# Scheduling of the attention slot loop: ScalarE value-reorder pieces, and the TensorE waits around the PV and normaliser transposes in the shared output bank

A Trainium2 kernel in raw Bass, reviewed for correctness before it was run.

## The reference

~~~python
import numpy as np
import jax
import jax.numpy as jnp
def _softmax(x, axis=-1):
    return jax.nn.softmax(x, axis=axis)
def _gelu(x):
    return jax.nn.gelu(x, approximate=True)
def _silu(x):
    return jax.nn.silu(x)
def _sigmoid(x):
    return jax.nn.sigmoid(x)
def _layernorm(x, axis=-1, eps=1e-05):
    m = jnp.mean(x, axis=axis, keepdims=True)
    v = jnp.var(x, axis=axis, keepdims=True)
    return (x - m) / jnp.sqrt(v + eps)
def _scatter_add(tgt, idx, src, axis=0):
    return tgt.at[idx].add(src)
def _segment_sum(src, seg, n):
    return jax.ops.segment_sum(src, seg, n)
kernel_name = 'mk_cond_resid_d4_seqx_r8_71c83c'
def setup_inputs(seed: int=0):
    np.random.seed(seed)
    _w = jnp.asarray
    def _rec_inputs():
        import jax
        import jax.numpy as jnp
        _rk = jax.random.key(seed)
        x = -7.109e-05 + 0.9999 * jax.random.normal(jax.random.fold_in(_rk, 1), (128, 32, 256), jnp.float32)
        _lenS = 32 - jax.random.randint(jax.random.fold_in(_rk, 7), (128,), 0, max(1, 32 // 4) + 1, jnp.int32)
        _lenS2 = 32 - jax.random.randint(jax.random.fold_in(_rk, 8), (128,), 0, max(1, 32 // 4) + 1, jnp.int32)
        itok_B_1_198 = jax.random.randint(jax.random.fold_in(_rk, 11), (128,), 1, 199, jnp.int32)
        itok_Bx257_0_4111 = jax.random.randint(jax.random.fold_in(_rk, 12), (128, 257), 0, 514, jnp.int32)
        itok_B_37_3939 = jax.random.randint(jax.random.fold_in(_rk, 13), (128,), 37, 3940, jnp.int32)
        itok_B_0_7 = jax.random.randint(jax.random.fold_in(_rk, 14), (128,), 0, 8, jnp.int32)
        itok_B_0_6 = jax.random.randint(jax.random.fold_in(_rk, 15), (128,), 0, 7, jnp.int32)
        return (x, itok_B_1_198, itok_Bx257_0_4111, itok_B_37_3939, itok_B_0_7, itok_B_0_6)
    x, itok_B_1_198, itok_Bx257_0_4111, itok_B_37_3939, itok_B_0_7, itok_B_0_6 = _rec_inputs()
    def _L0_cond_setup():
        import jax, jax.numpy as jnp
        import numpy as np
        B, C, T = (128, 32, 256)
        S, D = (200, 32)
        key = jax.random.key(seed)
        k1, k2, k3 = jax.random.split(key, 3)
        x = jax.random.normal(k1, (B, C, T), dtype=jnp.float32)
        conditions = jax.random.randint(k2, (B,), 0, S, dtype=jnp.int64)
        weights = jax.random.normal(k3, (S, C, D), dtype=jnp.float32) / jnp.sqrt(jnp.float32(C))
        return {'x': x, 'conditions': conditions, 'weights': weights}
    _L0_cond_all = _L0_cond_setup()
    _L0_cond_in = {k: v for k, v in _L0_cond_all.items() if k in ('weights',)}
    del _L0_cond_all
    def _L1_cond_setup():
        import jax, jax.numpy as jnp
        import numpy as np
        H, G, HD = (8, 4, 32)
        GSZ = H // G
        BLOCK = 16
        WINDOW = 128
        SCALE = 256.0 ** (-0.5)
        EPS = 1e-06
        THETA = 10000.0
        B, T, D = (16, 4, 256)
        NBLK = 257
        def _rms(x, scale):
            var = jnp.mean(x * x, axis=-1, keepdims=True)
            return x * jax.lax.rsqrt(var + EPS) * (1.0 + scale)
        def _rope(x, pos):
            half = HD // 2
            inv = 1.0 / THETA ** (jnp.arange(half, dtype=jnp.float32) / half)
            ang = pos[:, :, None].astype(jnp.float32) * inv
            cos = jnp.cos(ang)[:, None, :, :]
            sin = jnp.sin(ang)[:, None, :, :]
            x1, x2 = (x[..., :half], x[..., half:])
            return jnp.concatenate([x1 * cos - x2 * sin, x2 * cos + x1 * sin], axis=-1)
        key = jax.random.key(seed)
        ks = jax.random.split(key, 10)
        inv_d = 1.0 / np.sqrt(D)
        return {'x': jax.random.normal(ks[0], (B, T, D), jnp.float32), 'Wq': jax.random.normal(ks[1], (H * HD, D), jnp.float32) * inv_d, 'Wk': jax.random.normal(ks[2], (G * HD, D), jnp.float32) * inv_d, 'Wv': jax.random.normal(ks[3], (G * HD, D), jnp.float32) * inv_d, 'Wo': jax.random.normal(ks[4], (D, H * HD), jnp.float32) * inv_d, 'q_norm_scale': jax.random.normal(ks[5], (HD,), jnp.float32) * 0.02, 'k_norm_scale': jax.random.normal(ks[6], (HD,), jnp.float32) * 0.02, 'k_blocks': jax.random.normal(ks[7], (B * NBLK, G, BLOCK, HD), jnp.float32), 'v_blocks': jax.random.normal(ks[8], (B * NBLK, G, BLOCK, HD), jnp.float32), 'block_tables': jnp.arange(B * NBLK, dtype=jnp.int32).reshape(B, NBLK), 'kv_lens': jax.random.randint(ks[9], (B,), 0, 512, dtype=jnp.int32)}
    _L1_cond_all = _L1_cond_setup()
    _L1_cond_in = {k: v for k, v in _L1_cond_all.items() if k in ('Wq', 'Wk', 'Wv', 'Wo', 'q_norm_scale', 'k_norm_scale', 'k_blocks', 'v_blocks')}
    del _L1_cond_all
    def _L2_cond_setup():
        import jax, jax.numpy as jnp
        import numpy as np
        B, C, D, T, N_SUBJECTS = (128, 32, 32, 256, 8)
        key = jax.random.key(seed)
        kx, ks, kw = jax.random.split(key, 3)
        x = jax.random.normal(kx, (B, C, T), dtype=jnp.float32)
        subjects = jax.random.randint(ks, (B,), 0, N_SUBJECTS, dtype=jnp.int64)
        weights = jax.random.normal(kw, (N_SUBJECTS, C, D), dtype=jnp.float32) * (1.0 / C ** 0.5)
        return {'x': x, 'subjects': subjects, 'weights': weights}
    _L2_cond_all = _L2_cond_setup()
    _L2_cond_in = {k: v for k, v in _L2_cond_all.items() if k in ('weights',)}
    del _L2_cond_all
    def _L3_cond_setup():
        import jax, jax.numpy as jnp
        import numpy as np
        B, T, D_IN, D_OUT = (16, 256, 256, 256)
        N_ADAPTERS, RANK = (8, 16)
        key = jax.random.key(seed)
        k_x, k_w, k_a, k_b, k_s, k_idx = jax.random.split(key, 6)
        x = jax.random.normal(k_x, (B, T, D_IN), dtype=jnp.float32)
        W = jax.random.normal(k_w, (D_OUT, D_IN), dtype=jnp.float32) * (1.0 / np.sqrt(D_IN))
        A = jax.random.normal(k_a, (N_ADAPTERS, RANK, D_IN), dtype=jnp.float32) * 0.02
        Bm = jax.random.normal(k_b, (N_ADAPTERS, D_OUT, RANK), dtype=jnp.float32) * 0.02
        scalings = jnp.ones((N_ADAPTERS,), dtype=jnp.float32)
        adapter_idx = jax.random.randint(k_idx, (B,), 0, N_ADAPTERS, dtype=jnp.int32)
        return {'x': x, 'W': W, 'A': A, 'Bm': Bm, 'scalings': scalings, 'adapter_idx': adapter_idx}
    _L3_cond_all = _L3_cond_setup()
    _L3_cond_in = {k: v for k, v in _L3_cond_all.items() if k in ('W', 'A', 'Bm', 'scalings')}
    del _L3_cond_all
    return {'x': x, 'itok_B_1_198': itok_B_1_198, 'itok_Bx257_0_4111': itok_Bx257_0_4111, 'itok_B_37_3939': itok_B_37_3939, 'itok_B_0_7': itok_B_0_7, 'itok_B_0_6': itok_B_0_6, 'L0_cond_weights': _L0_cond_in['weights'], 'L1_cond_Wq': _L1_cond_in['Wq'], 'L1_cond_Wk': _L1_cond_in['Wk'], 'L1_cond_Wv': _L1_cond_in['Wv'], 'L1_cond_Wo': _L1_cond_in['Wo'], 'L1_cond_q_norm_scale': _L1_cond_in['q_norm_scale'], 'L1_cond_k_norm_scale': _L1_cond_in['k_norm_scale'], 'L1_cond_k_blocks': _L1_cond_in['k_blocks'], 'L1_cond_v_blocks': _L1_cond_in['v_blocks'], 'L2_cond_weights': _L2_cond_in['weights'], 'L3_cond_W': _L3_cond_in['W'], 'L3_cond_A': _L3_cond_in['A'], 'L3_cond_Bm': _L3_cond_in['Bm'], 'L3_cond_scalings': _L3_cond_in['scalings']}
def reference(x, itok_B_1_198, itok_Bx257_0_4111, itok_B_37_3939, itok_B_0_7, itok_B_0_6, L0_cond_weights, L1_cond_Wq, L1_cond_Wk, L1_cond_Wv, L1_cond_Wo, L1_cond_q_norm_scale, L1_cond_k_norm_scale, L1_cond_k_blocks, L1_cond_v_blocks, L2_cond_weights, L3_cond_W, L3_cond_A, L3_cond_Bm, L3_cond_scalings):
    import jax
    import jax.numpy as jnp
    def _L0_cond_ref(x, conditions, weights):
        import jax, jax.numpy as jnp
        import numpy as np
        B, C, T = (128, 32, 256)
        S, D = (200, 32)
        w = weights[conditions]
        return jnp.einsum('bct,bcd->bdt', x, w)
    def _L1_cond_ref(x, Wq, Wk, Wv, Wo, q_norm_scale, k_norm_scale, k_blocks, v_blocks, block_tables, kv_lens):
        import jax, jax.numpy as jnp
        import numpy as np
        H, G, HD = (8, 4, 32)
        GSZ = H // G
        BLOCK = 16
        WINDOW = 128
        SCALE = 256.0 ** (-0.5)
        EPS = 1e-06
        THETA = 10000.0
        B, T, D = (16, 4, 256)
        NBLK = 257
        def _rms(x, scale):
            var = jnp.mean(x * x, axis=-1, keepdims=True)
            return x * jax.lax.rsqrt(var + EPS) * (1.0 + scale)
        def _rope(x, pos):
            half = HD // 2
            inv = 1.0 / THETA ** (jnp.arange(half, dtype=jnp.float32) / half)
            ang = pos[:, :, None].astype(jnp.float32) * inv
            cos = jnp.cos(ang)[:, None, :, :]
            sin = jnp.sin(ang)[:, None, :, :]
            x1, x2 = (x[..., :half], x[..., half:])
            return jnp.concatenate([x1 * cos - x2 * sin, x2 * cos + x1 * sin], axis=-1)
        Bx, Tx, _ = x.shape
        q = jnp.einsum('btd,od->bto', x, Wq).reshape(Bx, Tx, H, HD).transpose(0, 2, 1, 3)
        k = jnp.einsum('btd,od->bto', x, Wk).reshape(Bx, Tx, G, HD).transpose(0, 2, 1, 3)
        v = jnp.einsum('btd,od->bto', x, Wv).reshape(Bx, Tx, G, HD).transpose(0, 2, 1, 3)
        q = _rms(q, q_norm_scale)
        k = _rms(k, k_norm_scale)
        pos = kv_lens[:, None] + jnp.arange(Tx, dtype=jnp.int32)
        q = _rope(q, pos)
        k = _rope(k, pos)
        slot = pos // BLOCK
        off = pos % BLOCK
        blk = jnp.take_along_axis(block_tables, slot, axis=1)
        k_blocks = k_blocks.at[blk, :, off, :].set(k.transpose(0, 2, 1, 3))
        v_blocks = v_blocks.at[blk, :, off, :].set(v.transpose(0, 2, 1, 3))
        k_all = k_blocks[block_tables].transpose(0, 2, 1, 3, 4).reshape(Bx, G, -1, HD)
        v_all = v_blocks[block_tables].transpose(0, 2, 1, 3, 4).reshape(Bx, G, -1, HD)
        S = k_all.shape[2]
        qg = q.reshape(Bx, G, GSZ, Tx, HD)
        scores = jnp.einsum('bghtd,bgsd->bghts', qg, k_all) * SCALE
        kpos = jnp.arange(S, dtype=jnp.int32)
        allowed = (kpos[None, None, :] <= pos[:, :, None]) & (kpos[None, None, :] > pos[:, :, None] - WINDOW)
        scores = jnp.where(allowed[:, None, None, :, :], scores, -jnp.inf)
        p = jax.nn.softmax(scores, axis=-1)
        o = jnp.einsum('bghts,bgsd->bghtd', p, v_all).reshape(Bx, H, Tx, HD)
        o = o.transpose(0, 2, 1, 3).reshape(Bx, Tx, H * HD)
        return jnp.einsum('bto,do->btd', o, Wo)
    def _L2_cond_ref(x, subjects, weights):
        import jax, jax.numpy as jnp
        import numpy as np
        B, C, D, T, N_SUBJECTS = (128, 32, 32, 256, 8)
        w = weights[subjects]
        out = jnp.einsum('bct,bcd->bdt', x, w)
        return out
    def _L3_cond_ref(x, W, A, Bm, scalings, adapter_idx):
        import jax, jax.numpy as jnp
        import numpy as np
        B, T, D_IN, D_OUT = (16, 256, 256, 256)
        N_ADAPTERS, RANK = (8, 16)
        H = jnp.einsum('btd,od->bto', x, W)
        A_b = A[adapter_idx]
        B_b = Bm[adapter_idx]
        s_b = scalings[adapter_idx]
        xa = jnp.einsum('btd,brd->btr', x, A_b)
        delta = jnp.einsum('btr,bor->bto', xa, B_b)
        delta = jax.lax.stop_gradient(delta * s_b[:, None, None])
        return H + delta
    x = x + _L0_cond_ref(x, itok_B_1_198, L0_cond_weights)
    x = x + _L1_cond_ref(x, L1_cond_Wq, L1_cond_Wk, L1_cond_Wv, L1_cond_Wo, L1_cond_q_norm_scale, L1_cond_k_norm_scale, L1_cond_k_blocks, L1_cond_v_blocks, itok_Bx257_0_4111, itok_B_37_3939)
    x = x + _L2_cond_ref(x, itok_B_0_7, L2_cond_weights)
    x = x + _L3_cond_ref(x, L3_cond_W, L3_cond_A, L3_cond_Bm, L3_cond_scalings, itok_B_0_6)
    return x
_drawn_inputs = setup_inputs
def setup_inputs(seed=0):
    import zlib
    import numpy as np
    out = dict(_drawn_inputs(seed))
    spreads = {'L3_cond_scalings': (1.0, 0.6)}
    factors = {'L1_cond_q_norm_scale': 8.0,
     'L1_cond_k_norm_scale': 64.0,
     'L1_cond_k_blocks': 3.441,
     'L3_cond_A': 2.986,
     'L3_cond_Bm': 2.944,
     'L1_cond_Wk': 3.034}
    for name, (base, spread) in spreads.items():
        noise = np.random.default_rng([zlib.crc32(name.encode()), seed]).standard_normal(out[name].shape)
        drawn = base * np.exp(spread * noise) if base else spread * noise
        out[name] = jnp.asarray(drawn.astype(out[name].dtype))
    for name, factor in factors.items():
        out[name] = (out[name] * factor).astype(out[name].dtype)
    return out
~~~

## The kernel before

This version passed the check below.

Parts that the change does not touch are left out, as marked.

~~~python
import math
from contextlib import ExitStack
import concourse.bass as bass
from concourse import mybir
def cond_resid_kernel(
    nc, x, cond, table, kvlen, subj, adapt, w0, wq, wk, wv, wo, qscale, kscale, k_blocks, v_blocks, w2, w3, a3, b3, s3, out
):
    f32, bf16, i32 = mybir.dt.float32, mybir.dt.bfloat16, mybir.dt.int32
    ALU = mybir.AluOpType
    ACT = mybir.ActivationFunctionType
    AX = mybir.AxisListType
    B, C, T = x.shape
    NBLK = table.shape[1]
    POOL_BLOCKS, G, BLOCK, HD = k_blocks.shape
    H = wq.shape[0] // HD
    HPG = H // G
    KVD = G * HD
    WINDOW = 128
    W = 11
    WP = 12
    KEYS = W * BLOCK
    GB = 8
    ROWS = GB * W
    NG = B // GB
    TB = 128 // C
    NT = B // TB
    NS = (C + BLOCK - 2) // BLOCK + 1
    NW = NS * B
    HB = BLOCK // 2
    HK = HB * W
    NA, RANK = a3.shape[0], a3.shape[1]
    SCALE = 256.0 ** -0.5
    EPS = 1e-6
    SKIP = 16384.0
    DROP = 1048576.0
    NEG = -1e30
    HALF = HD // 2
# ... lines 38 to 41 left out
    q_d = nc.dram_tensor("q_spill", [NT, 128, T], f32, kind="Internal").ap()
    v_d = nc.dram_tensor("values_by_group", [NG, BLOCK, ROWS, KVD], f32, kind="Internal").ap()
    x1_d = nc.dram_tensor("x1_spill", [NT, 128, T], f32, kind="Internal").ap()
    w0_d = nc.dram_tensor("w0_picked", [B, C * C], f32, kind="Internal").ap()
    w2_d = nc.dram_tensor("w2_picked", [B, C * C], f32, kind="Internal").ap()
    new_d = nc.dram_tensor("written_blocks", [NW * BLOCK, 2 * KVD], f32, kind="Internal").ap()
# ... lines 48 to 50 left out
    with ctx:
        def sb(name, shape, dt=f32):
            return ctx.enter_context(nc.sbuf_tensor(name, shape, dt))
        def sem(name):
            return ctx.enter_context(nc.semaphore(name))
# ... lines 56 to 84 left out
        SPILLS = 12
# ... lines 86 to 181 left out
        QUERIES = list(range(8, 24)) + list(range(2)) + list(range(24, NT)) + list(range(2, 8))
# ... lines 183 to 188 left out
        ps_u = [ctx.enter_context(nc.psum_tensor(f"score_banks{i}", [128, 2, 512], f32)) for i in range(2)]
        ps = [ps_u[i // 2][:, i % 2, :] for i in range(4)] + [
            ctx.enter_context(nc.psum_tensor(f"bank{i}", [128, 512], f32)) for i in range(4, 8)]
        ps_t, ps_o, ps_m = ps[4], ps[5], [ps[6], ps[7]]
        NORM_AT = TB * HPG * C
# ... lines 194 to 229 left out
        s_qk, s_max, s_exp, s_rec, s_rrep, s_pt, s_ptc, s_pv = (
            sem(n) for n in ("qk_done", "max_done", "exp_done", "rec_done", "rec_spread", "p_turned", "pT_copied", "pv_done"))
        s_nt, s_ntc = sem("norm_turned"), sem("norm_copied")
        s_oc, s_pen1, s_pen, s_qrd = (sem(n) for n in ("oT_copied", "pen_distance", "pen_ready", "q_roped"))
        s_full = [sem(f"misc_full{i}") for i in range(2)]
# ... lines 235 to 244 left out
        PREP = {0: [("k0", None)], 1: [("k1", None)], 3: [("qT", 0)], 4: [("k2", None)], 5: [("k3", None)], 7: [("qT", 1)]}
        FIRST_PREP = {0: [("qT", 0)], 1: [("qT", 1)], 2: [("k0", None)], 3: [("k1", None)], 4: [("k2", None)],
                      5: [("k3", None)]}
        FIN = {3: ("x2", 7), 0: ("x3", 8), 1: ("xa", 9), 2: ("x4", 10)}
        LAST = 4 * (NT - 1) + 11
        BANK = {"x4": 0, "qT": 0, "x3": 1, "x2": 1, "xa": 1, "k0": 0, "k1": 0, "k2": 0, "k3": 0}
# ... lines 251 to 266 left out
        FIRST_KEYS = [(f"k{i}", 0) for i in range(4)]
# ... lines 268 to 274 left out
        PER_LOOP = [16, 12]
        LOOPS = B // 16 - 2
        EARLY = 4
        ROPE = 6
# ... lines 279 to 325 left out
        def _(dve):
# ... lines 327 to 411 left out
            BIG = 12582912.0
            TWO_PI = 2.0 * math.pi
# ... lines 414 to 416 left out
            PI = 3.1415925
# ... lines 418 to 552 left out
            def rope_step(cur, prev, lookup=None):
# ... lines 554 to 585 left out
                if prev is not None:
                    kwait(twice)
                    better = kop(v.scalar_tensor_tensor(kn[:, i, 6, :], kn[:, i, 5, :], -3.0, kn[:, i, 3, :], ALU.add, ALU.mult))
                if cur is not None and lookup is not None:
                    look_up_block(lookup)
                if cur is not None:
# ... lines 592 to 677 left out
            def slot(it, k):
                b = 16 * it + k
                if k % 2 == 0 and 0 <= k < B:
                    dve.wait_ge(s_qk, 8 * it + k // 2 + 1)
                    for half in range(2):
                        v.tensor_reduce(nmax[:, k // 2 % 2, 2 * half:2 * half + 2], ps_u[half][:, :, 0:KEYS], AX.X, ALU.max,
                                        negate=True).then_inc(s_max, 1)
                if k % 2 == 0 and 0 <= k // 2 - 1 < B // 2:
                    j = k // 2 - 1
                    dve.wait_ge(s_exp, b)
# ... lines 688 to 691 left out
                    v.tensor_copy(rrep[:, j % 2, :].rearrange("p (g d) -> p g d", g=G),
                                  rrec[:, j % 2, :].unsqueeze(2).broadcast_to([128, G, HD])).then_inc(s_rrep, 1)
                if k % 4 == 2 and 0 <= (k - 6) // 4 < NT:
                    n = (k - 6) // 4
                    dve.wait_ge(s_ntc, 4 * it + n + 1)
                    dve.wait_ge(s_pv, 8 * it + 2 * n + 2)
                    v.tensor_tensor(oT[n % 2][:, :, :, :].rearrange("p h f t -> p f h t"),
                                    ps_o[:, 0:NORM_AT].rearrange("p (f h t) -> p f h t", f=TB, h=HPG),
                                    norm[n % 2][:, :].rearrange("p (f h t) -> p f h t", f=TB, h=HPG), ALU.mult).then_inc(s_oc, 1)
                for kind, n in fin_step(k):
                    bank, _ = misc((kind, n), it)
                    if kind == "x3":
                        await_step(dve, (kind, n), it)
                        v.tensor_copy(x3T[n % 2][:, :, :].rearrange("p c t -> p (c t)"), ps_m[bank][:, 0:T]).then_inc(s_empty[bank], 1)
                if k % 2 == 0 and k >= 0:
                    copy_keys(it, k)
                for n in rope_tiles(k, 2):
# ... lines 709 to 726 left out
                for kind, n in fin_step(k):
# ... lines 728 to 732 left out
                    if kind == "xa":
                        await_step(dve, (kind, n), it)
                        v.tensor_tensor(xam[n % 2][:, :].rearrange("p (f t) -> p f t", f=TB),
                                        ps_m[bank][:, 0:128].rearrange("p (f t) -> p f t", f=TB),
                                        amask[:, bass.ds(16 * it + 4 * n, TB)].unsqueeze(2).broadcast_to([128, TB, C]),
                                        ALU.mult).then_inc(s_empty[bank], 1)
                if k % 2 == 1 and k > 0:
                    copy_keys(it, k)
            run_slots(dve, slot)
        @block.gpsimd
        def _(pool):
# ... lines 744 to 860 left out
            def slot(it, k):
# ... lines 862 to 872 left out
                i, j, grp = (kk // 8) % 2, kk % 8, kk // 8 + 2
                if j == 4 and k > 0 and grp < NG:
                    fills = it + kk // 16 + 1
                    pool.wait_ge(s_gnew[i], 16 * fills)
                    gather_new(i, 2 * it + grp, 8 * fills + 8)
                if k % 8 == 5 and k >= 0 and k // 8 + 4 < NG:
                    gather_old(k // 8 % 2, 2 * it + k // 8 + 4)
            run_slots(pool, slot)
        @block.sync
        def _(sp):
# ... lines 883 to 933 left out
            def slot(it, k):
                grp = k // 8 + 1
                for n in rope_tiles(k, 2):
                    if n + 2 < NT:
                        sp.wait_ge(s_rope, ROPE * rope_of_tile(4 * it + n) + ROPE)
                        past_waits()
                        sp.dma_start(qs[n % 2][:, :], q_d[4 * it + n + 2, :, :]).then_inc(s_q[n % 2], 16)
                if k in (5, 11) or k > 11 and k % 8 == 3 and grp < NG:
                    sp.wait_ge(s_vst[grp % 2], 16 * (it + grp // 2) + 16)
                    if grp >= 2:
# ... lines 944 to 947 left out
                for kind, n in fin_step(k):
                    if kind == "x2" and n + 4 < NT:
                        await_copied(sp, (kind, n), it)
                        sp.dma_start(xin[n % 4][:, :], x1_d[4 * it + n + 4, :, :]).then_inc(s_x1[n % 4], 16)
                    if kind == "x4":
                        await_copied(sp, (kind, n), it)
                        sp.dma_start(out_t[4 * it + n, :, :], x4s[n % 2][:, :]).then_inc(s_out[n % 2], 16)
                if k % 8 == 5 and k > 0 and k // 8 + 2 < NG:
                    grp = k // 8 + 2
                    sp.wait_ge(s_gnew[grp % 2], 16 * (it + grp // 2) + 16)
# ... lines 958 to 963 left out
        def _(act):
# ... lines 965 to 967 left out
            a.activation(bd[:, :, :].rearrange("p n d -> p (n d)"), zcol[:, :].broadcast_to([128, NT * 128]), ACT.Copy).then_inc(s_bdz, 1)
            act.dma_start(wnat[:, 0:2, :], wk.rearrange(halves, c=2)).then_inc(s_wk, 16)
            act.dma_start(wnat[:, 2:4, :], wv.rearrange(halves, c=2)).then_inc(s_wk, 16)
            act.dma_start(adapt_i[:, :], adapt.rearrange("(b u) -> b u", u=1)).then_inc(s_adapt, 16)
            act.dma_start(gain[:, 0, :], qscale.partition_broadcast(128)).then_inc(s_gain, 16)
            act.dma_start(gain[:, 1, :], kscale.partition_broadcast(128)).then_inc(s_gain, 16)
            act.dma_start(scal_col[:, :], s3.rearrange("(a u) -> a u", u=1).broadcast_to([NA, RANK])).then_inc(s_scal, 16)
            for at, w, s_w in ((4, wq, s_wq), (8, wo, s_wo), (12, w3, s_w3)):
                for r in range(2):
                    rows = w[128 * r:128 * r + 128, :]
                    act.dma_start(wnat[:, at + 2 * r:at + 2 * r + 2, :], rows.rearrange(halves, c=2)).then_inc(s_w, 16)
            act.dma_start(wnat[:, 16:18, :], a3.rearrange("a r (c d) -> (a r) c d", c=2)).then_inc(s_ab, 16)
            def copy_weights(i, dst, src):
                act.wait_ge(s_wt, i + 1)
                a.activation(dst[:, :, :].rearrange("p c o -> p (c o)"), src[:, :], ACT.Copy).then_inc(s_wtc, 1)
            for i, dst in enumerate((wkvT, wqT)):
                copy_weights(i, dst, ps[i])
            act.wait_ge(s_bdz, 1)
            act.wait_ge(s_pickw[0], 16)
            load_bd(act, 1)
            act.wait_ge(s_dset, mark["angles"])
            a.activation(trig[:, 1, :, :], trig[:, 0, :, :], ACT.Sin).then_inc(s_trig, 1)
            act.wait_ge(s_trig, 1)
            a.activation(trig[:, 0, :, :], trig[:, 0, :, :], ACT.Sin, scale=0.5).then_inc(s_trig, 1)
            act.wait_ge(s_trig, 2)
            a.activation(trig[:, 0, :, :], trig[:, 0, :, :], ACT.Square).then_inc(s_trig, 1)
            act.wait_ge(s_trig, 3)
            a.activation(trig[:, 0, :, :], trig[:, 0, :, :], ACT.Copy, scale=-2.0, bias=1.0).then_inc(s_trig, 1)
            def permute_base(i, j):
                act.wait_ge(s_bg[2 * i + j], 16)
                a.activation(new[i][:, :, j, :].rearrange("p o (g d) -> p g o d", g=G),
                             old[i][:, j, :].rearrange("p (g o d) -> p g o d", g=G, o=BLOCK), ACT.Copy).then_inc(s_perm, 1)
                if j == 1:
                    act.wait_ge(s_perm, 2)
                    act.dma_start(new_rows[0], new[i][:, :, :, :].rearrange("p o k c -> p (o k c)")).then_inc(s_bs[i], 16)
            def copy_x1T(n):
                act.wait_ge(s_l0, n + 1)
                if n in (8, 24):
                    act.wait_ge(s_bs[n // 16], 16)
                a.activation(x1T_tile(n).rearrange("p c t -> p (c t)"), ps[n % 2][:, 0:T], ACT.Copy).then_inc(s_xtc, 1)
            def copy_kv_x1(n):
                act.wait_ge(s_kvp, n + 1)
                if n == 8:
                    act.wait_ge(s_permd, 2)
                if n >= 24:
                    act.wait_ge(s_scat[n - 24], 16)
                a.activation(kv_tile(n), ps[4 + n % 2][:, 0:2 * KVD], ACT.Copy).then_inc(s_kvc, 1)
                if n >= 4:
                    act.wait_ge(s_spill[n % 4], 16 * (n // 4))
                a.activation(x1s[n % 4][:, :], ps[2 + n % 2][:, 0:T], ACT.Copy).then_inc(s_x1c, 1)
            def squares(i, src):
                if i > 0:
                    act.wait_ge(s_krope, mark[f"reduced{i - 1}"])
                outer, inner = src.shape[1:3]
                a.activation(rp[:, 0, :].rearrange("p (a h d) -> p a h d", a=outer, d=HD), src, ACT.Square).then_inc(s_sq, 1)
            def square_keys(p):
                tiles = old_by_tile[:, 2 * p - 8:2 * p - 6, :] if 4 <= p < 12 else kv[:, 2 * p % 8:2 * p % 8 + 2, :]
                act.wait_ge(s_kvc, 2 * p + 2)
                squares(p, tiles[:, :, 0:KVD].rearrange("p a (h d) -> p a h d", d=HD))
            def root(i):
                act.wait_ge(s_kms, i + 1)
                a.activation(kn[:, i % 2, 2, :], kn[:, i % 2, 1, :], ACT.Sqrt).then_inc(s_sqrt, 1)
            def regroup_wo():
                act.wait_ge(s_wo, 32)
                act.wait_ge(s_wt, 1)
                for r in range(2):
                    a.activation(wnat[:, 2 * r:2 * r + 2, :].rearrange("p h (g d) -> p h g d", g=G),
                                 wnat[:, 8 + 2 * r:10 + 2 * r, :].rearrange("p b c -> p (b c)").rearrange("p (g h d) -> p h g d", g=G, h=HPG),
                                 ACT.Copy).then_inc(s_woh, 1)
            LATE_WEIGHTS = {8: (2, woT, ps[7]), 10: (3, w3T, ps[6]), 12: (4, abT, ps[7])}
            a.activation(qr[1][:, :], zcol[:, :].broadcast_to([128, T]), ACT.Copy).then_inc(s_zero, 1)
            act.wait_ge(s_zero, 1)
            act.dma_start(new_rows[1].rearrange("b (o c) -> b o c", c=T), qr[1][:, :].unsqueeze(1).broadcast_to([128, BLOCK, T])).then_inc(s_zfill, 16)
            permute_base(0, 0)
            copy_x1T(0)
            permute_base(0, 1)
            for n in range(NT):
                if n + 1 < NT:
                    copy_x1T(n + 1)
                copy_kv_x1(n)
                if n % 2 == 1:
                    square_keys(n // 2)
                elif n > 0:
                    root(n // 2 - 1)
                if n == 5:
                    regroup_wo()
                if n in LATE_WEIGHTS:
                    copy_weights(*LATE_WEIGHTS[n])
            root(NT // 2 - 1)
            def first_pieces(i):
                act.wait_ge(s_gold[i], 32)
                for piece in range(4):
                    a.activation(*reordered_piece(i, 1, piece), ACT.Copy).then_inc(s_order[i], 1)
            by_tile = w2_d.rearrange("(n f) (c d) -> f c n d", f=TB, d=C)
            for i, n in enumerate(QUERIES):
                act.wait_ge(s_qp, i + 1)
                if n >= 4 and spilled.index(n) >= SPILLS:
                    act.wait_ge(s_qsp[spilled.index(n) % SPILLS], 16 * (spilled.index(n) // SPILLS))
                if n >= 4 and 8 <= spilled.index(n) < SPILLS:
                    act.wait_ge(s_spill[spilled.index(n) - 8], 16 * (NT // 4))
                a.activation(q1_tile(n), ps[i % 2][:, 0:T], ACT.Copy).then_inc(s_qc, 1)
                if i == 0:
                    act.wait_ge(s_dset, mark["second"])
                a.activation(pens[:, i, :], keypos[:, :], ACT.Square, bias=tok_off[:, i:i + 1]).then_inc(s_pen1, 1)
                if n == 1:
                    root(NT // 2)
                if n < 2:
                    act.wait_ge(s_qc, i + 1)
                    squares(NT // 2 + n, q1s[n].rearrange("p (g h d) -> p g h d", g=G, d=HD))
                if n == 24:
                    root(NT // 2 + 1)
                    a.activation(exp_of_zero[:, :], zcol[:, :], ACT.Exp)
                if n == 11:
                    act.wait_ge(s_pickw[1], 16)
                    for f in range(TB):
                        act.dma_start(bd[C * f:C * f + C, :, C * f:C * f + C], by_tile[f]).then_inc(s_bd2, 16)
                if n == 0:
                    first_pieces(0)
                if n == NT - 1:
                    first_pieces(1)
            V_PIECES = {4: (0,), 5: (1,), 6: (2,), 7: (3,)}
            def exponentials(it, k, half):
                if 0 <= k < B:
                    if half == 0 and k >= 4:
                        act.wait_ge(s_rec, 8 * it + k // 2 - 1)
                        act.wait_ge(s_pt, 16 * it + k - 2)
                    act.wait_ge(s_max, 16 * it + k + half + 1)
                    for i in range(2):
                        g = 2 * half + i
                        last = a.activation(pex[:, k // 2 % 2, g, :], ps_u[half][:, i, 0:KEYS], ACT.Exp,
                                            bias=nmax[:, k // 2 % 2, g:g + 1], accum_out=rsum[:, k // 2 % 2, g:g + 1])
                    last.then_inc(s_exp, 1)
            def copy_turned(it, k, half):
                if 0 <= k // 2 - 1 < B // 2:
                    if half == 0 and k >= 4:
                        act.wait_ge(s_pv, 8 * it + k // 2 - 1)
                    act.wait_ge(s_pt, 16 * it + k - 1 + half)
                    a.activation(pT[:, 2 * half:2 * half + 2, :, :].rearrange("p g c r -> p (g c r)"), ps_t[0:HK, :],
                                 ACT.Copy).then_inc(s_ptc, 1)
            def slot(it, k):
                b = 16 * it + k
                if k % 4 == 2 and 0 <= (k - 6) // 4 < NT:
                    n = (k - 6) // 4
                    act.wait_ge(s_nt, 8 * it + 2 * n + 2)
                    if n >= 2:
                        act.wait_ge(s_oc, 4 * it + n - 1)
                    a.activation(norm[n % 2][:, :], ps_o[:, NORM_AT:2 * NORM_AT], ACT.Copy).then_inc(s_ntc, 1)
                i, pieces = pieces_in_slot(k, V_PIECES)
                if k % 2 == 0:
                    exponentials(it, k, 0)
                    copy_turned(it, k, 0)
                    exponentials(it, k, 1)
                for kind, n in fin_step(k - 1):
                    bank, _ = misc((kind, n), it)
                    if kind == "x4":
                        if k >= 11:
                            act.wait_ge(s_out[n % 2], 16 * (2 * it + n // 2) + 16)
                        await_step(act, (kind, n), it)
                        a.activation(x4s[n % 2][:, :], ps_m[bank][:, 0:T], ACT.Copy).then_inc(s_empty[bank], 1)
                if k % 2 == 1:
                    copy_turned(it, k - 1, 1)
                for piece in pieces:
                    if piece == 0:
                        await_refill(act, k, it, True)
                    a.activation(*reordered_piece(i, 1, piece), ACT.Copy).then_inc(s_order[i], 1)
                for kind, n in prep_steps(k):
                    bank, _ = misc((kind, n), it)
                    m = ps_m[bank]
                    if kind == "qT":
                        await_step(act, (kind, n), it)
                        a.activation(qT[n // 2 % 2][:, TB * (n % 2):TB * (n % 2) + TB, :, :],
                                     m[:, 0:HPG * 128].rearrange("p (h f t) -> p f h t", h=HPG, f=TB),
                                     ACT.Copy, scale=SCALE).then_inc(s_empty[bank], 1)
            run_slots(act, slot)
        @block.tensor
        def _(pe):
            mm, turn_over = nc.tensor.matmul, nc.tensor.transpose
            def turn_weights(i, bank):
                o = bank[:, :].rearrange("p (c o) -> p c o", c=2)
                for c in range(2):
                    for r in range(2):
                        dst = o[:, c, 128 * r:128 * r + 128]
                        if i == 0:
                            src = wnat[:, 2 * r + c, :]
                        elif i == 2:
                            src = wnat[:, 2 * r + c, :]
                        elif i == 4:
                            src = wnat[:, 16 + 2 * c + r, :]
                        else:
                            src = wnat[:, 4 * i + 2 * r + c, :]
                        last = turn_over(dst, src, ident[:, :])
                last.then_inc(s_wt, 1)
            def row_in_every_partition(s_done):
                mm(ps[6][:, 0:NW], ones[:, :], diag[:, :, :].rearrange("p s b -> p (s b)"), start=True, stop=True).then_inc(s_done, 1)
            def relay(rows, bank):
                for at, i in enumerate(rows):
                    last = mm(bank[:, NT * at:NT * at + NT], spread[:, i, :], of_tile[:, :], start=True, stop=True)
                return last
            pe.wait_ge(s_cchain, cmark_ones)
            pe.wait_ge(s_dset, mark["diag"])
            row_in_every_partition(s_wrow)
            pe.wait_ge(s_dset, mark["positions"])
            relay((1, 2), ps[5]).then_inc(s_places, 1)
            pe.wait_ge(s_wk, 32)
            turn_weights(0, ps[0])
            pe.wait_ge(s_dset, mark["same"])
            for s in range(NS):
                for t in range(NS):
                    last = mm(ps[7][:, s * (BLOCK + 1):(s + 1) * (BLOCK + 1)], same[:, t, 128 * s:128 * s + 128], valid[:, t, :],
                              start=(t == 0), stop=(t == NS - 1))
            last.then_inc(s_later, 1)
            pe.wait_ge(s_wq, 32)
            turn_weights(1, ps[1])
            pe.wait_ge(s_dset, mark["owner"])
            row_in_every_partition(s_crow)
            pe.wait_ge(s_wtc, 2)
            pe.wait_ge(s_dset, mark["placed"])
            def first_stage(n):
                if n % 8 == 0:
                    pe.wait_ge(s_bd0[n // 8], 16 * TB)
                pe.wait_ge(s_xin[n % 4], 16 * (n // 4) + 16)
                if n >= 2:
                    pe.wait_ge(s_xtc, n - 1)
                for c in range(2):
                    last = mm(ps[n % 2][:, 128 * c:128 * c + 128], xin[n % 4][:, 128 * c:128 * c + 128], bd[:, n, :],
                              start=True, stop=True)
                last.then_inc(s_l0, 1)
            def project(n):
                pe.wait_ge(s_xtc, n + 1)
                if n >= 2:
                    pe.wait_ge(s_kvc, n - 1)
                    pe.wait_ge(s_x1c, n - 1)
                xT = x1T_tile(n)
                for c in range(2):
                    last = turn_over(ps[2 + n % 2][:, 128 * c:128 * c + 128], xT[:, c, :], ident[:, :])
                last.then_inc(s_tr1, 1)
                for c in range(2):
                    last = mm(ps[4 + n % 2][:, 0:2 * KVD], xT[:, c, :], wkvT[:, c, :], start=(c == 0), stop=(c == 1))
                last.then_inc(s_kvp, 1)
            first_stage(0)
            for n in range(NT):
                if n + 1 < NT:
                    first_stage(n + 1)
                project(n)
                if n == 3:
                    pe.wait_ge(s_dset, mark["spread"])
                    relay((0,), ps[6]).then_inc(s_relay, 1)
                if n == 7:
                    pe.wait_ge(s_woh, 2)
                    turn_weights(2, ps[7])
                if n == 9:
                    pe.wait_ge(s_w3i, 2)
                    pe.wait_ge(s_dset, mark["tokens"])
                    turn_weights(3, ps[6])
                if n == 11:
                    pe.wait_ge(s_ab, 48)
                    pe.wait_ge(s_wtc, 3)
                    turn_weights(4, ps[7])
                if n == 29:
                    pe.wait_ge(s_wtc, 5)
                    pe.wait_ge(s_dset, mark["reads"])
                    for j in range(2):
                        mm(ps[7][0:ROWS, NG * j:NG * j + NG], gspread[:, j, :, :].rearrange("p w f -> p (w f)"), of_group[:, :],
                           start=True, stop=True)
                    mm(ps[7][:, 128:128 + B], ones[:, :], adiag[:, :], start=True, stop=True).then_inc(s_reads, 1)
            for i, n in enumerate(QUERIES):
                if i >= 2:
                    pe.wait_ge(s_qc, i - 1)
                xT = x1T_tile(n)
                for c in range(2):
                    last = mm(ps[i % 2][:, 0:T], xT[:, c, :], wqT[:, c, :], start=(c == 0), stop=(c == 1))
                last.then_inc(s_qp, 1)
            pe.wait_ge(s_kvc, NT)
            pe.wait_ge(s_x1c, NT)
            pe.wait_ge(s_qc, NT)
            pe.wait_ge(s_dset, mark["amask"])
            pe.wait_ge(s_cchain, cmark_all)
            pe.wait_ge(s_pen, 1)
            def misc_step(it, kind, n):
                bank, _ = misc((kind, n), it)
                m = ps_m[bank]
                if kind == "qT":
                    pe.wait_ge(s_qrd, 4 * it + n + 1)
                    await_bank(pe, (kind, n), it)
                    for h in range(HPG):
                        last = turn_over(m[:, 128 * h:128 * h + 128],
                                         qr[n % 2][:, 128 * h:128 * h + 128], ident[:, :])
                if kind[0] == "k":
                    i, o0 = n % 2, 4 * int(kind[1])
                    if kind == "k0":
                        pe.wait_ge(s_gnew[i], 16 * (it + n // 2) + 16)
                    await_bank(pe, (kind, n), it)
                    for o in range(4):
                        last = turn_over(m[:, ROWS * o:ROWS * o + ROWS], new[i][0:ROWS, o0 + o, 0, :], ident[0:ROWS, 0:ROWS])
                if kind == "x2":
                    pe.wait_ge(s_oc, 4 * it + n + 1)
                    await_bank(pe, (kind, n), it)
                    for h in range(HPG):
                        last = mm(m[:, 0:T], oT[n % 2][:, h, :, :].rearrange("p f t -> p (f t)"), woT[:, h, :],
                                  start=(h == 0), stop=(h == HPG - 1))
                if kind == "x3":
                    if n == 0:
                        pe.wait_ge(s_bd2, 16 * TB)
                    await_copied(pe, ("x2", n), it)
                    await_bank(pe, (kind, n), it)
                    for c in range(2):
                        last = mm(m[:, 128 * c:128 * c + 128], x2s[n % 2][:, 128 * c:128 * c + 128],
                                  bd[:, bass.ds(4 * it + n, 1), :].rearrange("p a b -> p (a b)"), start=True, stop=True)
                if kind == "xa":
                    await_copied(pe, ("x3", n), it)
                    await_bank(pe, (kind, n), it)
                    for c in range(2):
                        last = mm(m[:, 0:128], abT[:, 0, 128 * c:128 * c + 128], x3T[n % 2][:, c, :], start=(c == 0), stop=(c == 1))
                if kind == "x4":
                    await_copied(pe, ("xa", n), it)
                    await_bank(pe, (kind, n), it)
                    for c in range(2):
                        mm(m[:, 0:T], x3T[n % 2][:, c, :], w3T[:, c, :], start=(c == 0), stop=False)
                    last = mm(m[:, 0:T], xam[n % 2][:, :], abT[:, 1, :], start=False, stop=True)
                last.then_inc(s_full[bank], 1)
            def turn_half(it, k, half):
                pe.wait_ge(s_exp, 16 * it + k - 1 + half)
                if k >= 4 or half == 1:
                    pe.wait_ge(s_ptc, 16 * it + k - 2 + half)
                for i in range(2):
                    for c in range(2):
                        at = 128 * (2 * i + c)
                        last = turn_over(ps_t[0:HK, at:at + 128], pex[:, (k // 2 - 1) % 2, 2 * half + i, HK * c:HK * c + HK], ident[:, :])
                last.then_inc(s_pt, 1)
            def penalties(it, k, half):
                if k >= 2:
                    pe.wait_ge(s_exp, 16 * it + k - 1 + half)
                for i in range(2):
                    mm(ps_u[half][:, i, 0:KEYS], mask_sel[:, k // 2 % 2, :],
                       pens[:, bass.ds(4 * it + k // 4, 1), :].rearrange("p a k -> p (a k)"), start=True, stop=False)
            def slot(it, k):
                b = 16 * it + k
                if k % 2 == 0 and 0 <= k < B:
                    grp, f, n = k // 8, k % 8, k // 4
                    if k == 4:
                        pe.wait_ge(s_pen, 2)
                    if k % 4 == 0:
                        await_copied(pe, ("qT", n), it)
                    if f == 0:
                        await_keys(pe, grp, it)
                    if k == 0:
                        penalties(it, k, 0)
                    penalties(it, k, 1)
                    for f2 in range(2):
                        for g in range(G):
                            rows = slice(HD * g, HD * g + HD)
                            last = mm(ps_u[g // 2][HPG * C * f2:HPG * C * f2 + HPG * C, g % 2, 0:KEYS],
                                      qT[grp % 2][rows, f + f2, :, :].rearrange("p h t -> p (h t)"),
                                      kT[grp % 2][rows, f + f2, :, :].rearrange("p o w -> p (o w)"), start=False, stop=True)
                    last.then_inc(s_qk, 1)
                if k % 2 == 0 and 0 <= k - 4 < B:
                    kb = k - 4
                    pe.wait_ge(s_ptc, b - 2)
                    if kb % GB == 0:
                        pe.wait_ge(s_vin[kb // GB % 2], 32 * (it + kb // 16) + 32)
                    if kb % 4 == 0 and kb >= 4:
                        pe.wait_ge(s_oc, 4 * it + kb // 4)
                    if kb % 4 == 2:
                        pe.wait_ge(s_ntc, 4 * it + kb // 4 + 1)
                    for f2 in range(2):
                        f = kb % GB + f2
                        col = HPG * C * (f % TB)
                        for c in range(2):
                            for g in range(G):
                                last = mm(ps_o[HD * g:HD * g + HD, col:col + HPG * C], vg[kb // GB % 2][:, c, f, HD * g:HD * g + HD],
                                          pT[:, g, c, HPG * C * f2:HPG * C * f2 + HPG * C], start=(c == 0), stop=(c == 1))
                    last.then_inc(s_pv, 1)
                if k % 2 == 1 and 0 < k < B - 1:
                    penalties(it, k + 1, 0)
                if 0 <= k // 2 - 1 < B // 2:
                    turn_half(it, k - k % 2, k % 2)
                for kind, n in fin_step(k) + prep_steps(k):
                    misc_step(it, kind, n)
                if k % 2 == 1 and 0 <= k // 2 - 1 < B // 2:
                    j = k // 2 - 1
                    pe.wait_ge(s_rrep, 8 * it + j + 1)
                    at = NORM_AT + 128 * (j % 2)
                    turn_over(ps_o[:, at:at + 128], rrep[:, j % 2, :], ident[:, :]).then_inc(s_nt, 1)
            run_slots(pe, slot)
_INS = ["x", "itok_B_1_198", "itok_Bx257_0_4111", "itok_B_37_3939", "itok_B_0_7", "itok_B_0_6", "L0_cond_weights", "L1_cond_Wq",
        "L1_cond_Wk", "L1_cond_Wv", "L1_cond_Wo", "L1_cond_q_norm_scale", "L1_cond_k_norm_scale", "L1_cond_k_blocks",
        "L1_cond_v_blocks", "L2_cond_weights", "L3_cond_W", "L3_cond_A", "L3_cond_Bm", "L3_cond_scalings"]
_OUTS = [((128, 32, 256), "float32")]
def kernel(**inputs):
    import numpy as _np
    import concourse.bacc as _bacc
    from concourse import mybir as _mybir
    from concourse.bass_utils import run_bass_kernel_spmd as _run
    nc = _bacc.Bacc("TRN2", target_bir_lowering=False, num_devices=1)
    arrays, args = {}, []
    for name in _INS:
        a = _np.ascontiguousarray(inputs[name])
        arrays[f"in_{name}_dram"] = a
        args.append(nc.dram_tensor(f"in_{name}_dram", a.shape, _mybir.dt.from_np(a.dtype), kind="ExternalInput").ap())
    for i, (shape, dtype) in enumerate(_OUTS):
        dt = _mybir.dt.from_np(_np.dtype(dtype))
        args.append(nc.dram_tensor(f"out_{i}_dram", shape, dt, kind="ExternalOutput").ap())
    cond_resid_kernel(nc, *args)
    r = _run(nc, [arrays], core_ids=[0])
    return r.results[0]["out_0_dram"]
~~~

## The change

The change retunes the software-pipelined attention loop. ScalarE performs its four value-reorder pieces as two pairs, in slots 5 and 7 of every eight, so that slots 4 and 6 stay free for exponentials and normaliser copies. TensorE no longer waits for the normaliser copy before the second PV pair of a tile. It waits just before the next tile's first normaliser transpose, which is the instruction that overwrites the copied columns, so PV can start earlier.

~~~diff
--- before.py
+++ after.py
@@ -1084,9 +1084,9 @@
                 if n == 0:
                     first_pieces(0)
                 if n == NT - 1:
                     first_pieces(1)
-            V_PIECES = {4: (0,), 5: (1,), 6: (2,), 7: (3,)}
+            V_PIECES = {5: (0, 1), 7: (2, 3)}
             def exponentials(it, k, half):
                 if 0 <= k < B:
                     if half == 0 and k >= 4:
                         act.wait_ge(s_rec, 8 * it + k // 2 - 1)
@@ -1326,10 +1326,8 @@
                     if kb % GB == 0:
                         pe.wait_ge(s_vin[kb // GB % 2], 32 * (it + kb // 16) + 32)
                     if kb % 4 == 0 and kb >= 4:
                         pe.wait_ge(s_oc, 4 * it + kb // 4)
-                    if kb % 4 == 2:
-                        pe.wait_ge(s_ntc, 4 * it + kb // 4 + 1)
                     for f2 in range(2):
                         f = kb % GB + f2
                         col = HPG * C * (f % TB)
                         for c in range(2):
@@ -1345,8 +1343,10 @@
                     misc_step(it, kind, n)
                 if k % 2 == 1 and 0 <= k // 2 - 1 < B // 2:
                     j = k // 2 - 1
                     pe.wait_ge(s_rrep, 8 * it + j + 1)
+                    if j % 2 == 0 and j >= 2:
+                        pe.wait_ge(s_ntc, 4 * it + j // 2)
                     at = NORM_AT + 128 * (j % 2)
                     turn_over(ps_o[:, at:at + 128], rrep[:, j % 2, :], ident[:, :]).then_inc(s_nt, 1)
             run_slots(pe, slot)
 _INS = ["x", "itok_B_1_198", "itok_Bx257_0_4111", "itok_B_37_3939", "itok_B_0_7", "itok_B_0_6", "L0_cond_weights", "L1_cond_Wq",
~~~

## The check

The check is the build for the chip, then a run in the instruction-level simulator with its race detector on. The run must end, and the outputs must be finite and agree with the reference within bounds. The ways it can end:

A. it passes
B. a data race: two accesses to the same memory (SBUF, PSUM or DRAM) that nothing orders, a PSUM bank conflict among them
C. a semaphore race: a wait that different increments can meet, or an increment or clear that is not ordered with a wait and can change what the wait sees
D. deadlock or hang: instructions wait on each other for ever, whether the build finds the cycle, the simulator stops, or the run times out
E. NaN or inf turns up in an output or on the way
F. wrong values: finite, but they differ from the reference by more than the check allows
G. a read of memory that was never written or still holds another tile's data, or an access out of bounds
H. the build refuses the kernel: no space, an operand or instruction that the hardware rules do not allow, or a check of the builder such as low-precision accumulation
I. the chip stops the program with an error

## The review, before the run

**ps_o, the bank shared by PV and normaliser.** `ps_o` is `ps[5]`, a `[128, 512]` fp32 tensor, which is exactly one 2 KiB bank. `NORM_AT = TB * HPG * C` = 4·2·32 = 256. PV fills columns 0–255, and the transposed reciprocals fill 256–383 and 384–511.

For tile n the schedule is:
- PE turns j = 2n and 2n+1 in slots 4n+3 and 4n+5.
- PE runs PV pairs 2n and 2n+1 in slots 4n+4 and 4n+6.
- ACT reads `ps_o[:, NORM_AT:2 * NORM_AT]` in slot 4n+6, after `s_nt >= 8*it + 2n+2`.
- DVE reads columns 0–255 in slot 4n+6, after `s_ntc` and `s_pv`.

The deleted wait, `if kb % 4 == 2: pe.wait_ge(s_ntc, 4 * it + kb // 4 + 1)`, sat exactly between ACT's read and PV pair 2n+1. The question is whether anything else orders those two.

Take it = 0, n = 0, PE slot 6, kb = 2:
- `penalties(it, 6, 1)` needs `s_exp >= 6`, which ACT reaches in slot 4.
- PV needs `s_ptc >= b - 2` = 4. The copies in slots 2, 3, 4 and 5 bring it to 4, and the fourth is in ACT slot 5.
- The `s_vin` wait applies only at kb % 8 == 0, and the `s_oc` wait only at kb % 4 == 0 with kb >= 4.

ACT's normaliser copy is the first instruction of its slot 6, after everything PE has observed. In the other direction, ACT waits only for `s_nt` = 2, issued before PV pair 1. The two are therefore unordered.

PV writes rows `HD*g : HD*g+HD` for g = 0..3, which is all four quadrants, and ACT reads all 128 partitions. The columns are disjoint but bank and quadrants are the same. The Trainium skill's PSUM page says that a TensorE write and a ScalarE read in one bank and quadrant collide even at different columns. The pattern recurs for every tile. Moving pieces 0 and 1 into slot 5 also delays ACT's copy after slots k % 8 == 5, bringing it closer to PV.

**The relocated wait.** At j = 2n, `s_ntc >= 4*it + n` means that the copy of tile n−1 has finished, so overwriting columns 256–383 is safe. It adds little: `x2` of tile n−1 runs earlier in the same PE slot and waits `s_oc >= 4*it + n`, and DVE signals that only after `s_ntc`. That `s_oc` wait also keeps the turn off the bank while DVE reads it. The column reuse was therefore already covered, which suggests that the deleted wait was the bank guard.

**Other accesses to ps_o.** PV pair 2n waits for `s_oc`, so it follows the earlier DVE read. The DVE multiply waits for `s_pv` = 2n+2 and `s_ntc` = n+1. Both are safe.

**Semaphore counts and deadlock.** `s_ntc` rises by one per tile and four per 16-slot trip, matching `4 * it + j // 2`. ACT's copy of tile n−1 is in slot 4n+2 and needs a turn from slot 4n+1, so the wait in slot 4n+3 closes no cycle.

**V_PIECES.** All four pieces still run once per eight slots. Piece 0 still takes `await_refill`, one slot later in the same block of eight, and piece 3 stays in slot 7. The `s_order` total and its last position are unchanged, so consumers that wait for the full count should see no new cycle. `pieces_in_slot` and `await_refill` are not shown, which leaves a small doubt.

**Score, transpose and misc banks.** `s_exp`, `s_ptc`, and `s_full`/`s_empty` still guard them unchanged.

**Shapes, dtypes, numerics and initialisation.** No operand changes. Because the columns are disjoint, a model without bank conflicts would compute the same values.

The least trusted place is PV at kb % 4 == 2 against the ACT copy into `norm[n % 2]`. The remaining chance of a pass is that the detector considers only overlapping bytes.

Chances: A 13%, B 80%, C 1%, D 2%, E 0.5%, F 1.5%, G 1%, H 0.5%, I 0.5%.

Forecast: B

## The result

The version failed with a data race.

~~~text
PsumBankConflict: PSUM bank conflict (core 0): PE WRITE(bank5) and the earlier Activation READ(bank5) both use PSUM bank 5, partitions 0-31, and nothing orders them: the earlier instruction is Activation instruction #269 and engine PE is only synchronized with Activation instructions through #266. Two engines may not access one 2048-byte PSUM bank within the same 32-partition quadrant at the same time, reads included and whether or not their bytes overlap (here partitions 0-127 on Activation and 0-31 on PE): the bank is one single-ported RAM per partition and the hardware does not arbitrate. On trn2 the NEFF runs to completion and NRT reports TRAINIUM_NC_ERROR_TYPE_PSUM_COLLISION (NRT_EXEC_COMPLETED_WITH_ERR, code 1004), a colliding read can return corrupted data and a colliding Activation or DVE write is mostly dropped; measured for every pairing of a PE write, an Activation read or write and a DVE read or write in one block, clean across quadrants and across banks. Order the two with a semaphore wait, or put them on different banks. (neuron-cc's scheduler fences such pairs, in a pass concourse does not run; Tile serializes the accesses to each PSUM bank.)
Prior Instruction I-2861 : ACT Activation wait:S[norm_turned]>=2 out=[dt.float32@norm0_set:[[256, 128], [1, 256]]] in=[dt.float32@bank5_set+256:[[512, 128], [1, 256]], 0, 1, 0] func=ActivationFunctionType.Copy  update:S[norm_copied]++1
Current Instruction I-4000 :  PE Matmult wait:S[pT_copied]>=4 out=[dt.float32@bank5_set+128:[[512, 32], [1, 64]]] in=[dt.float32@pT_room_set:[[1024, 88], [1, 64]], dt.float32@blocks_room_set+3072:[[5632, 88], [1, 32]]] start_tensor_calc=True stop_tensor_calc=False tile_size=(128, 32) tile_position=(0, 0) 
~~~

## The repair

A later version passed the same check. Against the failing version:

~~~diff
--- before.py
+++ after.py
@@ -1100,38 +1100,38 @@
             def copy_turned(it, k, half):
                 if 0 <= k // 2 - 1 < B // 2:
                     if half == 0 and k >= 4:
                         act.wait_ge(s_pv, 8 * it + k // 2 - 1)
                     act.wait_ge(s_pt, 16 * it + k - 1 + half)
                     a.activation(pT[:, 2 * half:2 * half + 2, :, :].rearrange("p g c r -> p (g c r)"), ps_t[0:HK, :],
                                  ACT.Copy).then_inc(s_ptc, 1)
             def slot(it, k):
                 b = 16 * it + k
-                if k % 4 == 2 and 0 <= (k - 6) // 4 < NT:
-                    n = (k - 6) // 4
-                    act.wait_ge(s_nt, 8 * it + 2 * n + 2)
-                    if n >= 2:
-                        act.wait_ge(s_oc, 4 * it + n - 1)
-                    a.activation(norm[n % 2][:, :], ps_o[:, NORM_AT:2 * NORM_AT], ACT.Copy).then_inc(s_ntc, 1)
                 i, pieces = pieces_in_slot(k, V_PIECES)
                 if k % 2 == 0:
                     exponentials(it, k, 0)
                     copy_turned(it, k, 0)
                     exponentials(it, k, 1)
                 for kind, n in fin_step(k - 1):
                     bank, _ = misc((kind, n), it)
                     if kind == "x4":
                         if k >= 11:
                             act.wait_ge(s_out[n % 2], 16 * (2 * it + n // 2) + 16)
                         await_step(act, (kind, n), it)
                         a.activation(x4s[n % 2][:, :], ps_m[bank][:, 0:T], ACT.Copy).then_inc(s_empty[bank], 1)
                 if k % 2 == 1:
                     copy_turned(it, k - 1, 1)
+                if k % 4 == 1 and 0 <= (k - 5) // 4 < NT:
+                    n = (k - 5) // 4
+                    act.wait_ge(s_nt, 8 * it + 2 * n + 2)
+                    if n >= 2:
+                        act.wait_ge(s_oc, 4 * it + n - 1)
+                    a.activation(norm[n % 2][:, :], ps_o[:, NORM_AT:2 * NORM_AT], ACT.Copy).then_inc(s_ntc, 1)
                 for piece in pieces:
                     if piece == 0:
                         await_refill(act, k, it, True)
                     a.activation(*reordered_piece(i, 1, piece), ACT.Copy).then_inc(s_order[i], 1)
                 for kind, n in prep_steps(k):
                     bank, _ = misc((kind, n), it)
                     m = ps_m[bank]
                     if kind == "qT":
                         await_step(act, (kind, n), it)
@@ -1294,18 +1294,24 @@
                         at = 128 * (2 * i + c)
                         last = turn_over(ps_t[0:HK, at:at + 128], pex[:, (k // 2 - 1) % 2, 2 * half + i, HK * c:HK * c + HK], ident[:, :])
                 last.then_inc(s_pt, 1)
             def penalties(it, k, half):
                 if k >= 2:
                     pe.wait_ge(s_exp, 16 * it + k - 1 + half)
                 for i in range(2):
                     mm(ps_u[half][:, i, 0:KEYS], mask_sel[:, k // 2 % 2, :],
                        pens[:, bass.ds(4 * it + k // 4, 1), :].rearrange("p a k -> p (a k)"), start=True, stop=False)
+            def turn_norm(it, k):
+                if 0 <= k // 2 - 1 < B // 2:
+                    j = k // 2 - 1
+                    pe.wait_ge(s_rrep, 8 * it + j + 1)
+                    at = NORM_AT + 128 * (j % 2)
+                    turn_over(ps_o[:, at:at + 128], rrep[:, j % 2, :], ident[:, :]).then_inc(s_nt, 1)
             def slot(it, k):
                 b = 16 * it + k
                 if k % 2 == 0 and 0 <= k < B:
                     grp, f, n = k // 8, k % 8, k // 4
                     if k == 4:
                         pe.wait_ge(s_pen, 2)
                     if k % 4 == 0:
                         await_copied(pe, ("qT", n), it)
                     if f == 0:
@@ -1321,39 +1327,38 @@
                                       kT[grp % 2][rows, f + f2, :, :].rearrange("p o w -> p (o w)"), start=False, stop=True)
                     last.then_inc(s_qk, 1)
                 if k % 2 == 0 and 0 <= k - 4 < B:
                     kb = k - 4
                     pe.wait_ge(s_ptc, b - 2)
                     if kb % GB == 0:
                         pe.wait_ge(s_vin[kb // GB % 2], 32 * (it + kb // 16) + 32)
                     if kb % 4 == 0 and kb >= 4:
                         pe.wait_ge(s_oc, 4 * it + kb // 4)
+                    if kb % 4 == 2:
+                        pe.wait_ge(s_ntc, 4 * it + kb // 4 + 1)
                     for f2 in range(2):
                         f = kb % GB + f2
                         col = HPG * C * (f % TB)
                         for c in range(2):
                             for g in range(G):
                                 last = mm(ps_o[HD * g:HD * g + HD, col:col + HPG * C], vg[kb // GB % 2][:, c, f, HD * g:HD * g + HD],
                                           pT[:, g, c, HPG * C * f2:HPG * C * f2 + HPG * C], start=(c == 0), stop=(c == 1))
                     last.then_inc(s_pv, 1)
                 if k % 2 == 1 and 0 < k < B - 1:
                     penalties(it, k + 1, 0)
                 if 0 <= k // 2 - 1 < B // 2:
                     turn_half(it, k - k % 2, k % 2)
+                if k % 4 == 1:
+                    turn_norm(it, k)
                 for kind, n in fin_step(k) + prep_steps(k):
                     misc_step(it, kind, n)
-                if k % 2 == 1 and 0 <= k // 2 - 1 < B // 2:
-                    j = k // 2 - 1
-                    pe.wait_ge(s_rrep, 8 * it + j + 1)
-                    if j % 2 == 0 and j >= 2:
-                        pe.wait_ge(s_ntc, 4 * it + j // 2)
-                    at = NORM_AT + 128 * (j % 2)
-                    turn_over(ps_o[:, at:at + 128], rrep[:, j % 2, :], ident[:, :]).then_inc(s_nt, 1)
+                if k % 4 == 3:
+                    turn_norm(it, k)
             run_slots(pe, slot)
 _INS = ["x", "itok_B_1_198", "itok_Bx257_0_4111", "itok_B_37_3939", "itok_B_0_7", "itok_B_0_6", "L0_cond_weights", "L1_cond_Wq",
         "L1_cond_Wk", "L1_cond_Wv", "L1_cond_Wo", "L1_cond_q_norm_scale", "L1_cond_k_norm_scale", "L1_cond_k_blocks",
         "L1_cond_v_blocks", "L2_cond_weights", "L3_cond_W", "L3_cond_A", "L3_cond_Bm", "L3_cond_scalings"]
 _OUTS = [((128, 32, 256), "float32")]
 def kernel(**inputs):
     import numpy as _np
     import concourse.bacc as _bacc
     from concourse import mybir as _mybir
~~~

## Which parts matter

Each of these was run through the same check:

- only the part of the repair at lines 1109 to 1114 (from `if k % 4 == 2 and 0 <= (k - 6) // 4 < NT:`) of the failing version: deadlocked ("DeadlockException: Deadlock detected! / simulate(): machine quiescent with 7 timeline(s) still parked — deadlock: /   core 0 I-1737: parked on SemWait { wait: SyncWait { sync_type: semaphore, id: 211, ant_name: Some("ms_ready"), wait_mode: sem_ge_imm, wait_value: Some(3), wait_reg: None }, receive_overhead_ns: 35 }")
- only the part of the repair at lines 1129 to 1129 (from `for piece in pieces:`) of the failing version: failed with a data race ("RaceCondition: Single-core race (core 0) / WRITE(norm0) without proper synchronization with prior op WRITE(norm0) which is Activation instruction #267, but this WRITE is only synchronized with Activation instructions through #263. / Prior Instruction I-2857 : ACT Activation wait:S[norm_turned]>=2 out=[dt.float32@norm0_set:[[256, 128], [1, 256]]] in=[dt.float32@bank5_set+256:[[512, 128], [1, 256]], 0, 1, 0] func=ActivationFunctionType.Copy  update:S[norm_copied]++1")
- only the part of the repair at lines 1303 to 1303 (from `def slot(it, k):`) of the failing version: failed with a data race, as before
- only the part of the repair at lines 1330 to 1330 (from `for f2 in range(2):`) of the failing version: passed the check

## Why

**The fault.** The change deletes the wait that held a tile's second PV pair on TensorE back until ScalarE had finished that tile's read of bank 5:

`if kb % 4 == 2:`
`pe.wait_ge(s_ntc, 4 * it + kb // 4 + 1)`

ScalarE's read is `a.activation(norm[n % 2][:, :], ps_o[:, NORM_AT:2 * NORM_AT], ACT.Copy)`. TensorE's write is the PV matmul into `ps_o[HD * g:HD * g + HD, col:col + HPG * C]`. The columns differ (256–511 against 0–255), but `ps_o` is one 2 KiB bank and the read covers all 128 partitions.

**The arithmetic.** The failing matmul waits for `S[pT_copied]>=4` and writes `bank5_set+128`, 64 columns, partitions 0–31.
- `pe.wait_ge(s_ptc, b - 2)` gives 4 when b = 6, so `it` = 0, k = 6 and kb = 2.
- With f2 = 0, f = 2 and col = 64·2 = 128. Partitions 0–31 are g = 0.

This is the first matmul of tile 0's second PV pair. The copy it meets waits for `S[norm_turned]>=2` and writes `norm0`, so it is n = 0 in ScalarE's slot 6.

`s_ptc` reaches 4 at the `copy_turned` of ScalarE's slot 5. The new `V_PIECES` puts two pieces after that, and then slot 6 begins with the normaliser copy. This fits the tool's numbers: TensorE is synchronised through #266, and the copy is #269. Slot 6's other TensorE wait, `s_exp` at 6, is met in slot 4, which is earlier. `s_vin` and `s_oc` are not waited on at kb = 2. Nothing orders #269 and the matmul.

The relocated wait, `pe.wait_ge(s_ntc, 4 * it + j // 2)`, first acts at j = 2, in TensorE's slot 7. That comes after the PV write, and it guards the reuse of the copied columns. The bank needed a guard one PV pair earlier.

**What cures it.** The part at line 1330, which restores the deleted wait, passed alone. It is a real cure: `s_ntc` is incremented by the read itself, so the matmul cannot start before the read completes. It adds no cycle: the copy waits for the `s_nt` that TensorE gave in slot 5, before the PV pair in slot 6, and from n = 2 also for the `s_oc` of tile n−2, which does not depend on that pair.

**What does not.**
- Lines 1109–1114 alone remove the copy and with it the only printed `then_inc(s_ntc, 1)`. DVE's slot-6 `dve.wait_ge(s_ntc, ...)` and TensorE's slot-7 wait then have no producer. The run deadlocked. The message as printed names only a wait on `ms_ready`, whose path from here the printed code does not show.
- Line 1129 alone adds a second copy in slot 5 beside the one in slot 6. The two writes of `norm0` race (#267 against a later write synchronised through #263).
- Line 1303 alone only defines `turn_norm`, and it failed as before.

These parts, together with the rest of the last hunk, move the second turn of a tile and the copy earlier, so that the restored wait is likely to be met sooner. Since line 1330 passed alone, the cure does not need them. That rest of the last hunk, which drops the relocated wait, was not run alone. The `V_PIECES` change stayed in the passing versions, so it is not the fault.

**Not settled.** The tool reported one conflict. That the other tiles conflict as well is read from the printed waits, not seen in a run. Whether the moves save time is not run.

## On a chip

Yes, whenever the two accesses overlap in time. The Trainium skill's PSUM page reports that a TensorE write against a ScalarE read in one bank and quadrant raises `PSUM_COLLISION` (status 1004) even at disjoint columns, and that the colliding read mostly returns wrong data, which here would corrupt `norm`. Whether they would overlap in a given run on a chip is not shown.

## The review in hindsight

The review was right, in letter and in cause. The deciding step was to take the deleted wait at real numbers, "Take it = 0, n = 0, PE slot 6, kb = 2", and to list every other wait TensorE passes there: `s_exp >= 6` from ACT slot 4 and `s_ptc` = 4 from ACT slot 5, both earlier than the copy. It then refused to treat disjoint columns as safe. The tool named the same pair and the same `pT_copied` value of 4.

It also separated the two hazards. The relocated wait protects columns that the `x2` wait on `s_oc` already covered, while the deleted one protected the bank. The run of line 1330 alone bears out the second half; it kept the relocated wait, so it does not test whether that one was needed.

One remark could have been tighter. It says that moving the pieces "also delays ACT's copy". Two pieces precede the slot-6 copy in either version. What changes is that both, instead of one, now lie between the fourth `s_ptc` increment and the copy. This did not affect the forecast.

## What to carry to other kernels

When a wait is moved because the columns it seemed to protect are rewritten only later, check what else it ordered. Between two engines in PSUM the unit is the bank and the 32-partition quadrant, not the bytes. For each pair of engines on one bank, take the later instruction at a concrete trip, list every wait its engine has passed, and see whether any of them is signalled by the completion of the earlier access or by something ordered after that completion. A wait placed after the conflicting access cannot replace one placed before it.
